# Expert-output scatter-add split over two DRAM accumulators, with a final merge

A Trainium2 kernel in raw Bass, reviewed for correctness before it was run.

## The reference

~~~python
import numpy as np
import jax
import jax.numpy as jnp
def _softmax(x, axis=-1):
    return jax.nn.softmax(x, axis=axis)
def _gelu(x):
    return jax.nn.gelu(x, approximate=True)
def _silu(x):
    return jax.nn.silu(x)
def _sigmoid(x):
    return jax.nn.sigmoid(x)
def _layernorm(x, axis=-1, eps=1e-05):
    m = jnp.mean(x, axis=axis, keepdims=True)
    v = jnp.var(x, axis=axis, keepdims=True)
    return (x - m) / jnp.sqrt(v + eps)
def _scatter_add(tgt, idx, src, axis=0):
    return tgt.at[idx].add(src)
def _segment_sum(src, seg, n):
    return jax.ops.segment_sum(src, seg, n)
kernel_name = 'mk_seq_preln_d1_jaxref_r8_72a439'
def setup_inputs(seed: int=0):
    np.random.seed(seed)
    _w = jnp.asarray
    def _L0_attn_setup():
        import jax, jax.numpy as jnp
        import numpy as np
        B, N, D = (4, 512, 128)
        H, F = (16, 128)
        HD = D // H
        key = jax.random.key(seed)
        k1, k2, k3, k4, k5 = jax.random.split(key, 5)
        x = jax.random.normal(k1, (B, N, D), dtype=jnp.float32)
        W_qkv = jax.random.normal(k2, (3 * D, D), dtype=jnp.float32) * np.sqrt(2.0 / D)
        proj = jax.random.normal(k3, (H, HD, F), dtype=jnp.float32) / np.sqrt(HD)
        W_out = jax.random.normal(k4, (D, D), dtype=jnp.float32) * np.sqrt(2.0 / D)
        b_out = jnp.zeros((D,), dtype=jnp.float32)
        return {'x': x, 'W_qkv': W_qkv, 'proj': proj, 'W_out': W_out, 'b_out': b_out}
    _L0_attn_in = _L0_attn_setup()
    def _L0_ffn_setup():
        import jax, jax.numpy as jnp
        import numpy as np
        EMBED_DIM = 128
        HIDDEN_DIM = 512
        NUM_EXPERTS = 8
        TOP_K = 2
        key = jax.random.key(seed)
        ks = jax.random.split(key, 4)
        std1 = float(np.sqrt(2.0 / EMBED_DIM))
        std2 = float(np.sqrt(2.0 / HIDDEN_DIM))
        x = jax.random.normal(ks[0], (1, 256, EMBED_DIM), dtype=jnp.float32)
        w_router = jax.random.normal(ks[1], (EMBED_DIM, NUM_EXPERTS), dtype=jnp.float32) * 0.02
        w1 = jax.random.normal(ks[2], (NUM_EXPERTS, EMBED_DIM, HIDDEN_DIM), dtype=jnp.float32) * std1
        b1 = jnp.zeros((NUM_EXPERTS, HIDDEN_DIM), dtype=jnp.float32)
        w2 = jax.random.normal(ks[3], (NUM_EXPERTS, HIDDEN_DIM, EMBED_DIM), dtype=jnp.float32) * std2
        b2 = jnp.zeros((NUM_EXPERTS, EMBED_DIM), dtype=jnp.float32)
        return {'x': x, 'w_router': w_router, 'w1': w1, 'b1': b1, 'w2': w2, 'b2': b2}
    _L0_ffn_in = _L0_ffn_setup()
    _d = {'L0_attn_x': _L0_attn_in['x'], 'L0_attn_W_qkv': _L0_attn_in['W_qkv'], 'L0_attn_proj': _L0_attn_in['proj'], 'L0_attn_W_out': _L0_attn_in['W_out'], 'L0_attn_b_out': _L0_attn_in['b_out'], 'L0_ffn_w_router': _L0_ffn_in['w_router'], 'L0_ffn_w1': _L0_ffn_in['w1'], 'L0_ffn_b1': _L0_ffn_in['b1'], 'L0_ffn_w2': _L0_ffn_in['w2'], 'L0_ffn_b2': _L0_ffn_in['b2']}
    _x0 = _d['L0_attn_x']
    _d['L0_attn_x'] = jax.random.normal(jax.random.fold_in(jax.random.key(seed), 1), (8, 256, 128), dtype=_x0.dtype)
    del _x0
    return _d
def reference(L0_attn_x, L0_attn_W_qkv, L0_attn_proj, L0_attn_W_out, L0_attn_b_out, L0_ffn_w_router, L0_ffn_w1, L0_ffn_b1, L0_ffn_w2, L0_ffn_b2):
    def _L0_attn_ref(x, W_qkv, proj, W_out, b_out):
        import jax, jax.numpy as jnp
        import numpy as np
        B, N, D = (4, 512, 128)
        H, F = (16, 128)
        HD = D // H
        b, n, d = x.shape
        qkv = x @ W_qkv.T
        q, k, v = jnp.split(qkv, 3, axis=-1)
        reshp = lambda t: t.reshape(b, n, H, HD).transpose(0, 2, 1, 3)
        q, k, v = (reshp(q), reshp(k), reshp(v))
        q_p = jax.nn.elu(jnp.einsum('bhnd,hdf->bhnf', q, proj)) + 1.0
        k_p = jax.nn.elu(jnp.einsum('bhnd,hdf->bhnf', k, proj)) + 1.0
        kv = jnp.einsum('bhnf,bhnd->bhfd', k_p, v)
        attn = jnp.einsum('bhnf,bhfd->bhnd', q_p, kv)
        k_sum = k_p.sum(axis=2)
        z = 1.0 / (jnp.einsum('bhnf,bhf->bhn', q_p, k_sum) + 1e-08)
        attn = attn * z[..., None]
        attn = attn.transpose(0, 2, 1, 3).reshape(b, n, d)
        return attn @ W_out.T + b_out
    def _L0_ffn_ref(x, w_router, w1, b1, w2, b2):
        import jax, jax.numpy as jnp
        import numpy as np
        EMBED_DIM = 128
        HIDDEN_DIM = 512
        NUM_EXPERTS = 8
        TOP_K = 2
        orig_shape = x.shape
        xf = x.reshape(-1, EMBED_DIM)
        logits = xf @ w_router
        probs = jax.nn.softmax(logits, axis=-1)
        topk_w, topk_idx = jax.lax.top_k(probs, TOP_K)
        mask = jax.nn.one_hot(topk_idx, NUM_EXPERTS, dtype=xf.dtype)
        weights = jnp.sum(topk_w[..., None] * mask, axis=1)
        h = jnp.einsum('te,ieh->tih', xf, w1) + b1
        h = jax.nn.gelu(h)
        out = jnp.einsum('tih,ihe->tie', h, w2) + b2
        out = jnp.sum(out * weights[..., None], axis=1)
        return out.reshape(orig_shape)
    x = L0_attn_x
    x = x + _L0_attn_ref(_layernorm(x, axis=-1), L0_attn_W_qkv, L0_attn_proj, L0_attn_W_out, L0_attn_b_out)
    x = x + _L0_ffn_ref(_layernorm(x, axis=-1), L0_ffn_w_router, L0_ffn_w1, L0_ffn_b1, L0_ffn_w2, L0_ffn_b2)
    return x
_drawn_inputs = setup_inputs
def setup_inputs(seed=0):
    import zlib
    import numpy as np
    out = dict(_drawn_inputs(seed))
    spreads = {'L0_attn_b_out': (0.0, 0.1), 'L0_ffn_b1': (0.0, 0.377), 'L0_ffn_b2': (0.0, 0.378)}
    factors = {}
    for name, (base, spread) in spreads.items():
        noise = np.random.default_rng([zlib.crc32(name.encode()), seed]).standard_normal(out[name].shape)
        drawn = base * np.exp(spread * noise) if base else spread * noise
        out[name] = jnp.asarray(drawn.astype(out[name].dtype))
    for name, factor in factors.items():
        out[name] = (out[name] * factor).astype(out[name].dtype)
    return out
~~~

## The kernel before

This version passed the check below.

Parts that the change does not touch are left out, as marked.

~~~python
import math
from contextlib import ExitStack
import concourse.bass as bass
from concourse import mybir
F32 = mybir.dt.float32
F32R = mybir.dt.float32r
BF16 = mybir.dt.bfloat16
U32 = mybir.dt.uint32
I32 = mybir.dt.int32
ALU = mybir.AluOpType
ACT = mybir.ActivationFunctionType
AX = mybir.AxisListType
P = 128
D = 128
B, N = 8, 256
T = B * N // P
TPB = N // P
H, HD, F = 16, 8, 128
G = 4
HG = H // G
KS = 97
U = 16
RING = 4
FR = 8
SLOT = 16
CH = 4
TC = T // CH
E, HID = 8, 512
C = HID // P
EPS = 1e-5
WARM_UP = 3
CONSTS = 5
RT = 4
NR = T // RT
ROW = 130
BT = 256
CAP = T * P + BT
NB = 23
TRASH = E * CAP
XG_ROWS = TRASH + BT
FAR = 1 << 20
XS = 6
WS = 4
YS = 4
GS = 3
GT = 512
TG = GT // P
NG = T // TG
CV = dict(expert=(0, E), base=(E, 2 * E), thr=(2 * E, 3 * E), one=(3 * E, 4 * E),
          blk=(4 * E, 4 * E + NB), blkrow=(4 * E + NB, 4 * E + 2 * NB))
CV_COLS = 4 * E + 2 * NB
def build(nc, x, wqkvT, proj3, woT, bout, wr, wcat, b1, b2, ident, upper, cvec, dest, xg, out):
    with ExitStack() as ctx:
        def sb(name, shape, dt=F32):
            return ctx.enter_context(nc.sbuf_tensor(name, shape, dt))
        def ps(name, shape):
            return ctx.enter_context(nc.psum_tensor(name, shape, F32))
        def sem(name):
            return ctx.enter_context(nc.semaphore(name))
        ident_s = sb("ident_s", [P, P])
        wqkvT_s = sb("wqkvT_s", [D, 3 * D])
        woT_s = sb("woT_s", [D, D])
        bout_s = sb("bout_s", [P, D])
        proj_st = sb("proj_st", [KS, H * F], F32R)
        wr_s = sb("wr_s", [D, E])
        w_raw = sb("w_raw", [P, 2, 2, HID])
        w1 = sb("w1", [P, E, 2, HID], F32R)
        w2 = sb("w2", [P, E, C, 2, D], F32R)
        b1_s = sb("b1_s", [P, E, C])
        b2_s = sb("b2_s", [E, D])
        upper_s = sb("upper_s", [P, P])
        upper_b = sb("upper_b", [P, P], BF16)
        ones_b = sb("ones_b", [P, P], BF16)
        cv = sb("cv", [P, CV_COLS])
        dest_s = sb("dest_s", [P, T], U32)
        fill = sb("fill", [P, 2, ROW])
        half_neg = sb("half_neg", [P, TC])
        warm = sb("warm", [P, 1])
        x_all = sb("x_all", [P, T, D])
        stats = sb("stats", [P, T, 6])
        mv = sb("mv", [P, T, 2])
        rstd = sb("rstd", [P, T])
        qk_hi = sb("qk_hi", [D, 2, T * P], F32R)
        qk_lo = sb("qk_lo", [D, 2, T * P], F32R)
        v_all = sb("v_all", [P, T, D])
        v_z = sb("v_z", [P, 2, TPB, H, 2 * SLOT])
        stack = sb("stack", [P, 2, G, 2, N], F32R)
        exps = sb("exps", [P, RING, 512])
        feats = sb("feats", [P, FR, 512])
        kvT = sb("kvT", [P, 2 * F])
        kv_z = sb("kv_z", [F, H, 2 * SLOT])
        atT = sb("atT", [P, 2 * N])
        rden = sb("rden", [P, TPB * H])
        attn = sb("attn", [P, TPB, D])
        attnT = sb("attnT", [D, N])
        stats2 = sb("stats2", [P, TPB, 6])
        mv2 = sb("mv2", [P, TPB, 2])
        rstd2 = sb("rstd2", [P, TPB])
        xn2 = sb("xn2", [P, 2, 2, RT, ROW])
        xn2T = sb("xn2T", [D, 2, N])
        lmax = sb("lmax", [P, T])
        ls = sb("ls", [P, T, E])
        lexp = sb("lexp", [P, T, E])
        lsum = sb("lsum", [P, T])
        top8 = sb("top8", [P, T, 8])
        etop = sb("etop", [P, T, 2])
        topi = sb("topi", [P, T, 8], U32)
        topf = sb("topf", [P, T, 2])
        chosen = sb("chosen", [P, T, 2, E])
        mask = sb("mask", [P, T, E], BF16)
        run = sb("run", [P, NR, E], BF16)
        part = sb("part", [P, E])
        rank_s = sb("rank_s", [P, RT, E])
        prod = sb("prod", [P, RT, 2, E])
        posf = sb("posf", [P, T, 2])
        posu = sb("posu", [P, T, 2], U32)
        nblk = sb("nblk", [P, E])
        upto = sb("upto", [P, E])
        eblk = sb("eblk", [P, NB])
        first = sb("first", [P, NB])
        rowf = sb("rowf", [P, NB])
        rowi = sb("rowi", [P, NB], I32)
        ei = sb("ei", [P, NB], I32)
        b1_blk = sb("b1_blk", [P, WS, C])
        endi = sb("endi", [P, E], I32)
# ... lines 126 to 140 left out
        over = of_spare(E * E).rearrange("p (e j) -> p e j", e=E)
        past = of_spare(NB * E).rearrange("p (k e) -> p k e", e=E)
        pastn = of_spare(NB * E).rearrange("p (k e) -> p k e", e=E)
        st_flat = stack[:].rearrange("p k g s n -> p (k g s n)")
        w1_slot = [st_flat[:, k * 2 * HID:(k + 1) * 2 * HID].rearrange("p (h n) -> p h n", h=2) for k in range(WS)]
# ... lines 146 to 153 left out
        x_lo = [lo_flat[:, 2 * GT * GS + BT * k:2 * GT * GS + BT * (k + 1)] for k in range(WS)]
        y_sum = [exps[:, k, 0:BT].rearrange("p (j d) -> p j d", d=D) for k in range(YS)]
        y_out = [exps[:, k, BT:2 * BT].rearrange("p (j d) -> p j d", d=D) for k in range(YS)]
        gate_T = exps[0:E]
        x_g = x_all[:].rearrange("p (g t) d -> p g (t d)", t=TG)
        x_b = x_all[:].rearrange("p (b j) d -> p b (j d)", j=TPB)
        def cvec_of(name):
# ... lines 161 to 200 left out
        kvz_sb = sem("kvz_sb")
        atT_sb = sem("atT_sb")
        atok_ps = sem("atok_ps")
        den_done = sem("den_done")
        rden_done = sem("rden_done")
        attn_done = sem("attn_done")
        attnT_ps = sem("attnT_ps")
        attnT_sb = sem("attnT_sb")
        y_mm = sem("y_mm")
        x1_done = sem("x1_done")
        l2_stats = sem("l2_stats")
        l2_mv = sem("l2_mv")
        l2_veps = sem("l2_veps")
        l2_rstd = sem("l2_rstd")
        l2_xn = sem("l2_xn")
        xn2T_ps = sem("xn2T_ps")
        xn2T_sb = sem("xn2T_sb")
        logit_mm = sem("logit_mm")
        whi_done = sem("whi_done")
        wlo_done = sem("wlo_done")
        ones_done = sem("ones_done")
        route = sem("route")
        shifted = sem("shifted")
        topped = sem("topped")
        lexp_done = sem("lexp_done")
        mask_done = sem("mask_done")
        rank_mm = sem("rank_mm")
        rank_done = sem("rank_done")
        pos_done = sem("pos_done")
        gates_done = sem("gates_done")
        run_done = sem("run_done")
        dest_set = sem("dest_set")
        xn2_twice = sem("xn2_twice")
        sent = [sem("sent_first"), sem("sent_second")]
        count_mm = sem("count_mm")
        list_done = sem("list_done")
        ends_done = sem("ends_done")
        fill_set = sem("fill_set")
        filled = sem("filled")
        base_in = sem("base_in")
        gate_done = sem("gate_done")
        gateT_ps = sem("gateT_ps")
        gateT_sb = sem("gateT_sb")
        bias_mm = sem("bias_mm")
        bias_done = sem("bias_done")
        w1_in = [sem(f"w1_in_{s}") for s in range(WS)]
        xg_in = [sem(f"xg_in_{s}") for s in range(XS)]
        xT_mm = sem("xT_mm")
        xhi_done = sem("xhi_done")
        xlo_done = sem("xlo_done")
        hid_mm = sem("hid_mm")
        gelu_done = sem("gelu_done")
        ghi_act = sem("ghi_act")
        ghi_dve = sem("ghi_dve")
        glo_done = sem("glo_done")
        down_mm = sem("down_mm")
        ysum_done = sem("ysum_done")
        yout_done = sem("yout_done")
        y_sent = [sem(f"y_sent_{s}") for s in range(YS)]
        stack_in = [sem("stack_in_even"), sem("stack_in_odd")]
        stack_first = [sem(f"stack_first_{g}") for g in range(G)]
        def xnT_bank(c):
            return x_ps if c % 2 == 0 else kv_ps
        def tiles_of(r):
            return r * RT, (r + 1) * RT
        block = ctx.enter_context(nc.Block())
        @block.sync
        def _(sp):
            xt = x.rearrange("(t p) d -> p t d", p=P)
            sp.dma_start(x_all[:, 0:TC, :], xt[:, 0:TC, :]).then_inc(x_in[0], 16)
            sp.dma_start(ident_s[:], ident).then_inc(first_in, 16)
            sp.dma_start(wqkvT_s[:], wqkvT).then_inc(first_in, 16)
            sp.dma_start(x_all[:, TC:2 * TC, :], xt[:, TC:2 * TC, :]).then_inc(x_in[1], 16)
            sp.dma_start(x_all[:, 2 * TC:T, :], xt[:, 2 * TC:T, :]).then_inc(x_in[2], 16)
            sp.dma_start(proj_raw, proj3).then_inc(projw_in, 16)
            for k in range(2):
                sp.dma_start(w_raw[:, k, :, :], wcat[k]).then_inc(w_in[k], 16)
            hi_v = qk_hi[:].bitcast(F32).rearrange("p s (b n) -> p s b n", n=N)
            lo_v = qk_lo[:].bitcast(F32).rearrange("p s (b n) -> p s b n", n=N)
            def stack_batch(b):
                k = b % 2
                for g in range(G):
                    there = stack_first[g] if b == 0 else stack_in[k]
                    rows = slice(32 * g, 32 * g + 32)
                    for at, src in ((0, hi_v), (32, lo_v), (64, hi_v)):
                        sp.dma_start(st_f[at:at + 32, k, g, :, :], src[rows, :, b, :]).then_inc(there, 16)
            sp.dma_start(woT_s[:], woT).then_inc(consts_in, 16)
            sp.dma_start(bout_s[:], bout).then_inc(consts_in, 16)
            sp.dma_start(wr_s[:], wr).then_inc(consts_in, 16)
            sp.dma_start(b1_s[:], b1).then_inc(consts_in, 16)
            sp.dma_start(b2_s[:], b2).then_inc(consts_in, 16)
            sp.dma_start(upper_s[:], upper).then_inc(route_in, 16)
            sp.dma_start(cv[:], cvec).then_inc(route_in, 16)
            sp.dma_start(dest_s[:], dest).then_inc(route_in, 16)
            sp.wait_ge(fill_set, 1)
            sp.dma_start(xg[TRASH:TRASH + BT, :].rearrange("(p j) w -> p j w", j=2), fill[:]).then_inc(filled, 16)
            sp.wait_ge(hi_done, 1)
            sp.wait_ge(lo_done, 1)
            stack_batch(0)
            stack_batch(1)
            for b in range(2, B):
                sp.wait_ge(feat_mm, (b - 1) * U)
                sp.wait_ge(hi_done, b // 2 + 1)
                sp.wait_ge(lo_done, b // 2 + 1)
                stack_batch(b)
                sp.wait_ge(wlo_done, 2 * (b - 1))
                sp.dma_start(w_raw[:, b % 2, :, :], wcat[b]).then_inc(w_in[b % 2], 16)
            sp.wait_ge(feat_mm, B * U)
            sp.wait_ge(ends_done, 1)
            sp.wait_ge(wlo_done, 2 * E)
            sp.wait_ge(vz_done, 2 * B)
            def w1_of(k):
                s = k % WS
                if k >= WS:
                    sp.wait_ge(hid_mm, C * (k - WS + 1))
                    sp.wait_ge(gelu_done, C * (k - WS + 1))
                e = sp.value_load(ei[0:1, k:k + 1], min_val=0, max_val=E - 1)
                sp.dma_start(w1_slot_f[s], w1_f[:, bass.ds(e, 1), :, :]).then_inc(w1_in[s], 16)
                sp.dma_start(b1_blk[:, s, :], b1_s[:, bass.ds(e, 1), :]).then_inc(w1_in[s], 16)
            def rows_of(k):
                s = k % XS
                if k >= XS:
                    sp.wait_ge(yout_done, 2 * (k - XS + 1))
                    sp.wait_ge(y_sent[(k - XS) % YS], 32 * ((k - XS) // YS + 1))
                row = sp.value_load(rowi[0:1, k:k + 1], min_val=0, max_val=TRASH)
                sp.dma_start(xgs[:, s, :, :], xg[bass.ds(row, BT), :].rearrange("(j p) w -> p j w", p=P)
                             ).then_inc(xg_in[s], 16)
            for e in range(E):
                row = sp.value_load(endi[0:1, e:e + 1], min_val=0, max_val=TRASH)
                sp.dma_start(xg[bass.ds(row, BT), :].rearrange("(p j) w -> p j w", j=2), fill[:]).then_inc(filled, 16)
            sp.wait_ge(list_done, 2)
            for k in range(2):
                w1_of(k)
            ov = out.rearrange("(t p) d -> p t d", p=P)
            sp.wait_ge(sent[0], 16 * T)
            sp.wait_ge(sent[1], 16 * T)
            sp.wait_ge(filled, 16 * (E + 1))
            for k in range(2):
                rows_of(k)
            sp.wait_ge(bias_done, NG)
            sp.dma_start(ov, x_all[:]).then_inc(base_in, 16)
            for k in range(2, WS):
                w1_of(k)
                rows_of(k)
            for k in range(WS, NB):
                rows_of(k)
                w1_of(k)
            sp.wait_ge(base_in, 16)
            for s in range(YS):
                sp.wait_ge(y_sent[s], 32 * ((NB - s + YS - 1) // YS))
        @block.gpsimd
        def _(pool):
            pool.memset(half_neg[:], -0.5).then_inc(pool_set, 1)
            pool.memset(fill[:], 0.0).then_inc(pool_set, 1)
            pool.wait_ge(pool_set, 2)
            pool.memset(proj_st[96:97, :].bitcast(F32), 1.0).then_inc(ones_set, 1)
            pool.wait_ge(ones_set, 1)
            pool.memset(fill[:].bitcast(U32)[:, :, D], FAR).then_inc(fill_set, 1)
            pool.wait_ge(fill_set, 1)
            for c in range(CH):
                ts = slice(c * TC, (c + 1) * TC)
                pool.wait_ge(ln_mv, TC * (c + 1))
                pool.tensor_scalar(rstd[:, ts], mv[:, ts, 1], EPS, None, ALU.add).then_inc(ln_veps, 1)
                pool.wait_ge(ln_veps, c + 1)
                pool.tensor_tensor(rstd[:, ts], rstd[:, ts], half_neg[:], ALU.pow).then_inc(ln_rstd, 1)
            pool.wait_ge(ln_rstd, CH)
            for k in range(2):
                pool.memset(st_f[96:97, k].rearrange("p g s n -> p (g s n)"), 1.0).then_inc(ones_set, 1)
                pool.wait_ge(ones_set, k + 2)
            pool.memset(v_z[:], 0.0).then_inc(pool_set, 1)
            pool.memset(kv_z[:], 0.0).then_inc(pool_set, 1)
            pool.wait_ge(pool_set, 4)
            ones_at = v_z[:].rearrange("p k j (s l h) c -> p l (k j s) h c", s=2, l=2)
            for l in range(2):
                pool.memset(ones_at[:, l, :, :, SLOT * l + HD], 1.0).then_inc(pool_set, 1)
            v_src = v_all[:].rearrange("p (b j) (s l h d) -> p b l (j s) h d", j=TPB, s=2, l=2, h=HG)
            def v_z_of(b):
                pool.wait_ge(v_done, b // 2 + 1)
                if b >= 2:
                    pool.wait_ge(feat_used, b * U - (2 * U - 8))
                dst = v_z[:, b % 2, :, :, :].rearrange("p j (s l h) c -> p l (j s) h c", s=2, l=2)
                for l in range(2):
                    pool.tensor_copy(dst[:, l, :, :, SLOT * l:SLOT * l + HD], v_src[:, b, l]).then_inc(vz_done, 1)
            def norm_of(b):
                pool.wait_ge(l2_mv, 2 * b + 2)
                pool.tensor_scalar(rstd2[:], mv2[:, :, 1], EPS, None, ALU.add).then_inc(l2_veps, 1)
                pool.wait_ge(l2_veps, b + 1)
                pool.tensor_tensor(rstd2[:], rstd2[:], half_neg[:, 0:TPB], ALU.pow).then_inc(l2_rstd, 1)
                pool.wait_ge(l2_rstd, b + 1)
                k, at = b // 2 % 2, TPB * (b % 2)
                if b >= 4:
                    pool.wait_ge(xn2T_ps, b - 3)
                    pool.wait_ge(xn2_twice, b - 3)
                    for c in range(2):
                        pool.wait_ge(sent[c], 16 * RT * (b // 2 - 1))
# ... lines 396 to 403 left out
                pool.wait_ge(whi_done, 2 * e + 2)
                pool.tensor_tensor(w1[:, e, 1, :], w_raw[:, e % 2, 0, :], w1_f[:, e, 0, :],
                                   ALU.subtract).then_inc(wlo_done, 1)
                pool.tensor_tensor(w2[:, e, :, 1, :], w_raw[:, e % 2, 1, :].rearrange("p (c d) -> p c d", d=D),
                                   w2[:, e, :, 0, :].bitcast(F32), ALU.subtract).then_inc(wlo_done, 1)
            def send(r, c):
                t0, t1 = tiles_of(r)
                pool.wait_ge(gates_done, r + 1)
                pool.wait_ge(pos_done, r + 1)
                pool.wait_ge(dest_set, 4 * (r + 1))
                if c:
                    pool.wait_ge(xn2_twice, 2 * (r + 1))
                else:
                    pool.wait_ge(l2_xn, t1)
                for t in range(t0, t1):
                    pool.indirect_dma_start(out=xg, out_offset=bass.IndirectOffsetOnAxis(posu[:, t, c:c + 1], 0),
                                            in_=xn2[:, r % 2, c, t - t0, :], in_offset=None, bounds_check=XG_ROWS - 1,
                                            oob_is_err=False).then_inc(sent[c], 16)
            v_z_of(0)
            for b in range(B):
                if b + 1 < B:
                    v_z_of(b + 1)
                if b >= 2:
                    norm_of(b - 2)
                if b == 0:
                    pool.wait_ge(consts_in, 16 * CONSTS)
                    pool.wait_ge(ln_xn, T)
                    pool.tensor_tensor(x_all[:], x_all[:],
                                       bout_s[:].rearrange("p (o d) -> p o d", o=1).to_broadcast((P, T, D)),
                                       ALU.add).then_inc(xb_done, 1)
                if b >= 4:
                    send((b - 4) // 2, b % 2)
                w_lo_of(b)
            norm_of(B - 2)
            send(NR - 2, 0)
            norm_of(B - 1)
            send(NR - 2, 1)
            send(NR - 1, 0)
            send(NR - 1, 1)
            pool.wait_ge(base_in, 16)
            for k in range(NB):
                s = k % YS
                if k:
                    pool.wait_ge(y_sent[(k - 1) % YS], 32 * ((k - 1) // YS + 1))
                for j in range(2):
                    pool.wait_ge(yout_done, 2 * k + j + 1)
                    pool.indirect_dma_start(out=out, out_offset=bass.IndirectOffsetOnAxis(
                        xgs_u[:, k % XS, j, D:D + 1], 0), in_=y_out[s][:, j, :], in_offset=None, bounds_check=T * P - 1,
                        oob_is_err=False, compute_op=ALU.add).then_inc(y_sent[s], 16)
        @block.vector
        def _(dve):
            def stats_of(c):
                for t in range(c * TC, (c + 1) * TC):
                    dve.bn_stats(stats[:, t, :], x_all[:, t, :]).then_inc(ln_stats, 1)
                dve.wait_ge(ln_stats, (c + 1) * TC)
                for t in range(c * TC, (c + 1) * TC):
                    dve.bn_aggr(mv[:, t, :], stats[:, t, :]).then_inc(ln_mv, 1)
            def norm_of(c):
                dve.wait_ge(ln_rstd, c + 1)
                if c >= 2:
                    dve.wait_ge(xnT_ps, c - 1)
                for j in range(TC):
                    t = c * TC + j
                    dve.tensor_scalar(xn[:, c % 2, j, :], x_all[:, t, :], mv[:, t, 0:1], rstd[:, t:t + 1],
                                      ALU.subtract, ALU.mult).then_inc(ln_xn, 1)
            def lo_of(c):
                dve.wait_ge(hi_done, c + 1)
                cs = slice(c * TC * P, (c + 1) * TC * P)
                dve.tensor_tensor(qk_lo[:, :, cs], feat_ps[:, 2 * (c % 2):2 * (c % 2) + 2, :],
                                  qk_hi[:, :, cs].bitcast(F32), ALU.subtract).then_inc(lo_done, 1)
            dve.memset(atT[:], 0.0).then_inc(zeros_set, 1)
            dve.memset(ones_b[:], 1.0).then_inc(ones_done, 1)
            dve.wait_ge(x_in[0], 16)
            stats_of(0)
            dve.wait_ge(x_in[1], 16)
            stats_of(1)
            norm_of(0)
            dve.wait_ge(x_in[2], 16)
            stats_of(2)
            norm_of(1)
            stats_of(3)
            norm_of(2)
            lo_of(0)
            norm_of(3)
            lo_of(1)
            dve.wait_ge(proj_split, 1)
            dve.tensor_tensor(proj_st[64:96, :], proj_raw[64:96, :], proj_st[64:96, :].bitcast(F32),
                              ALU.subtract).then_inc(proj_split, 1)
            lo_of(2)
            lo_of(3)
# ... lines 494 to 504 left out
            def den_of(b):
                dve.wait_ge(atok_ps, b + 1)
                dve.tensor_scalar(rden[:], by_head[:, :, HD], 1e-8, None, ALU.add).then_inc(den_done, 1)
            def rden_of(b):
                dve.wait_ge(den_done, b + 1)
                dve.reciprocal(rden[:], rden[:]).then_inc(rden_done, 1)
            def attn_of(b):
                dve.wait_ge(rden_done, b + 1)
                dve.tensor_tensor(attn[:].rearrange("p j (h d) -> p (j h) d", d=HD), by_head[:, :, 0:HD],
                                  rden[:].rearrange("p (t o) -> p t o", o=1).to_broadcast((P, TPB * H, HD)),
                                  ALU.mult).then_inc(attn_done, 1)
            def x1_of(b):
                dve.wait_ge(y_mm, b + 1)
                dve.tensor_tensor(x_b[:, b, :], mix_ps[:, 0:TPB * D], x_b[:, b, :], ALU.add).then_inc(x1_done, 1)
            steps = 0
            def link(ins):
# ... lines 521 to 525 left out
            def over_experts(a, n):
                return a.rearrange("p (t o) -> p t o", o=1).to_broadcast((P, n, E))
            def lmax_of(r):
                t0, t1 = tiles_of(r)
# ... lines 530 to 552 left out
            def chosen_of(r):
                t0, t1 = tiles_of(r)
                linked()
                en = cvec_of("expert").rearrange("p (o e) -> p o e", o=1).to_broadcast((P, 2 * RT, E))
                tf = topf[:, t0:t1, :].rearrange("p t (c o) -> p (t c) o", o=1).to_broadcast((P, 2 * RT, E))
                link(dve.tensor_tensor(chosen[:, t0:t1].rearrange("p t c e -> p (t c) e"), en, tf, ALU.is_equal))
            def mask_of(r):
                t0, t1 = tiles_of(r)
                linked()
                dve.tensor_tensor(mask[:, t0:t1, :], chosen[:, t0:t1, 0, :], chosen[:, t0:t1, 1, :],
                                  ALU.add).then_inc(mask_done, 1)
            def run_of(r):
                t0, t1 = tiles_of(r)
                dve.wait_ge(mask_done, r + 1)
                by_e = mask[:, t0:t1, :].rearrange("p t e -> p e t")
                link(dve.tensor_reduce(part[:], by_e, AX.X, ALU.add))
                linked()
                if r == 0:
                    dve.tensor_copy(run[:, 0, :], part[:]).then_inc(run_done, 1)
                else:
                    dve.wait_ge(run_done, r)
                    dve.tensor_tensor(run[:, r, :], run[:, r - 1, :], part[:], ALU.add).then_inc(run_done, 1)
            def rank_of(r):
                t0, t1 = tiles_of(r)
                dve.wait_ge(rank_mm, r + 1)
                base = cvec_of("base").rearrange("p (o e) -> p o e", o=1).to_broadcast((P, RT, E))
                dve.tensor_tensor(rank_s[:], rank_ps[:, t0:t1, :], base, ALU.add).then_inc(rank_done, 1)
            def prod_of(r):
                t0, t1 = tiles_of(r)
                dve.wait_ge(rank_done, r + 1)
                rank = rank_s[:].rearrange("p t (o e) -> p t o e", o=1).to_broadcast((P, RT, 2, E))
                link(dve.tensor_tensor(prod[:], chosen[:, t0:t1], rank, ALU.mult))
            def pos_of(r):
                t0, t1 = tiles_of(r)
                linked()
                link(dve.tensor_reduce(posf[:, t0:t1, :], prod[:], AX.X, ALU.add))
            def posu_of(r):
                t0, t1 = tiles_of(r)
                linked()
                dve.tensor_copy(posu[:, t0:t1, :], posf[:, t0:t1, :]).then_inc(pos_done, 1)
            def lsum_of(r):
                t0, t1 = tiles_of(r)
                dve.wait_ge(lexp_done, 2 * r + 2)
                link(dve.tensor_reduce(lsum[:, t0:t1], lexp[:, t0:t1, :], AX.X, ALU.add))
            def rsum_of(r):
                t0, t1 = tiles_of(r)
                linked()
                link(dve.reciprocal(lsum[:, t0:t1], lsum[:, t0:t1]))
            def gates_of(r):
                t0, t1 = tiles_of(r)
                linked()
                if r >= 2:
                    for c in range(2):
                        dve.wait_ge(sent[c], 16 * RT * (r - 1))
                rs = lsum[:, t0:t1].rearrange("p (t o) -> p t o", o=1).to_broadcast((P, RT, 2))
                dve.tensor_tensor(xn2[:, r % 2, :, :, D + 1].rearrange("p c t -> p t c"), etop[:, t0:t1, :], rs, ALU.mult).then_inc(gates_done, 1)
            before = {9: lmax_of, 10: shift_of, 11: top_of, 12: top_index_of, 13: topf_of, 14: chosen_of, 15: mask_of}
# ... lines 610 to 671 left out
            cnt = mix_ps[:, 0:E]
            thr = cvec_of("thr").rearrange("p (o j) -> p o j", o=1).to_broadcast((P, E, E))
            link(dve.tensor_tensor(over, cnt.rearrange("p (e o) -> p e o", o=1).to_broadcast((P, E, E)), thr,
                                   ALU.is_gt))
            dve.tensor_tensor(endi[:], cnt, cvec_of("base"), ALU.add).then_inc(ends_done, 1)
            linked()
            link(dve.tensor_reduce(nblk[:], over, AX.X, ALU.add))
            linked()
            link(dve.tensor_tensor_scan(upto[:], cvec_of("one"), nblk[:], 0.0, ALU.mult, ALU.add))
            linked()
            stop = upto[:].rearrange("p (o e) -> p o e", o=1).to_broadcast((P, NB, E))
            number = cvec_of("blk").rearrange("p (k o) -> p k o", o=1).to_broadcast((P, NB, E))
            link(dve.tensor_tensor(past, stop, number, ALU.is_le))
            linked()
            link(dve.tensor_reduce(eblk[:], past, AX.X, ALU.add))
            link(dve.tensor_tensor(pastn, past, stop, ALU.mult))
            linked()
# ... lines 689 to 691 left out
            link(dve.scalar_tensor_tensor(out=rowf[:], in0=first[:], scalar=-float(BT), in1=cvec_of("blkrow"),
                                          op0=ALU.mult, op1=ALU.add))
            linked()
            link(dve.scalar_tensor_tensor(out=rowf[:], in0=eblk[:], scalar=float(CAP), in1=rowf[:], op0=ALU.mult,
                                          op1=ALU.add))
            linked()
            dve.tensor_scalar(rowi[:], rowf[:], float(TRASH), None, ALU.min).then_inc(list_done, 1)
# ... lines 699 to 701 left out
            for g in range(NG):
                dve.wait_ge(bias_mm, g + 1)
                dve.tensor_tensor(x_g[:, g, :], feat_ps[:, g, :], x_g[:, g, :], ALU.add).then_inc(bias_done, 1)
            def x_lo_of(k):
                dve.wait_ge(xhi_done, k + 1)
# ... lines 707 to 722 left out
            def y_of(k):
                s = k % YS
                dve.wait_ge(ysum_done, 2 * k + 2)
                if k >= YS:
                    dve.wait_ge(y_sent[s], 32 * (k // YS))
                for j in range(2):
                    dve.scalar_tensor_tensor(out=y_out[s][:, j, :], in0=y_ps[k % 2][:, j, D:2 * D],
                                             scalar=xgs[:, k % XS, j, D + 1:D + 2], in1=y_sum[s][:, j, :],
                                             op0=ALU.mult, op1=ALU.add).then_inc(yout_done, 1)
            x_lo_of(0)
            x_lo_of(1)
            for k in range(NB):
                gel_hi_of(k)
                gel_lo_of(k, 0)
                if k + 2 < NB:
                    x_lo_of(k + 2)
                gel_lo_of(k, 1)
                if k >= 2:
                    y_of(k - 2)
            y_of(NB - 2)
            y_of(NB - 1)
        @block.scalar
        def _(act):
# ... lines 746 to 845 left out
            def y_hi_of(k):
                s = k % YS
                act.wait_ge(down_mm, k + 1)
                if k >= YS:
                    act.wait_ge(yout_done, 2 * (k - YS + 1))
                for j in range(2):
                    act.activation(y_sum[s][:, j, :], y_ps[k % 2][:, j, 0:D], ACT.Copy,
                                   scale=xgs[:, k % XS, j, D + 1:D + 2]).then_inc(ysum_done, 1)
            x_hi_of(0)
            x_hi_of(1)
            for k in range(NB):
                if k >= GS:
                    act.wait_ge(glo_done, 2 * (k - GS + 1))
                for c in range(C):
                    act.wait_ge(hid_mm, C * k + 2 * (c // 2) + 2)
                    half = slice((c % 2) * BT, (c % 2 + 1) * BT)
                    act.activation(gel[k % GS][:, c // 2, half], feat_ps[:, 2 * (k % 2) + c // 2, half],
                                   ACT.Gelu_apprx_tanh, bias=b1_blk[:, k % WS, c:c + 1]).then_inc(gelu_done, 1)
                if k + 2 < NB:
                    x_hi_of(k + 2)
                act.wait_ge(gelu_done, C * k + C)
# ... lines 867 to 869 left out
                if k >= 2:
                    y_hi_of(k - 2)
            y_hi_of(NB - 2)
            y_hi_of(NB - 1)
        @block.tensor
        def _(pe):
# ... lines 876 to 971 left out
            def ranks_of(r):
# ... lines 973 to 975 left out
                if r:
                    pe.wait_ge(run_done, r)
                    earlier = run[:, r - 1, :].rearrange("p (o e) -> p o e", o=1).to_broadcast((P, RT, E))
                    pe.matmul(rank_ps[:, t0:t1, :], ones_b[:], earlier, start=False, stop=False)
                for s in range(1, RT):
# ... lines 981 to 1051 left out
            for g in range(NG):
                if g >= 2:
                    pe.wait_ge(gateT_sb, g - 1)
                for t in range(TG):
                    mm = pe.transpose((kv_ps, at_ps)[g % 2][0:E, t * P:(t + 1) * P], gate[:, g * TG + t, :], ident_s[:])
                mm.then_inc(gateT_ps, 1)
            for g in range(NG):
                pe.wait_ge(gateT_sb, g + 1)
                for t in range(TG):
                    mm = pe.matmul(feat_ps[:, g, t * P:(t + 1) * P], gate_T[:, g, t * P:(t + 1) * P], b2_s[:],
                                   start=True, stop=True)
# ... lines 1063 to 1102 left out
            x_of(1)
            for k in range(NB):
                up(k)
                if k + 2 < NB:
                    x_of(k + 2)
                if k >= 2:
                    down(k - 2)
            down(NB - 2)
            down(NB - 1)
_OUT = (B, N, D)
def kernel(L0_attn_x, L0_attn_W_qkv, L0_attn_proj, L0_attn_W_out, L0_attn_b_out, L0_ffn_w_router,
           L0_ffn_w1, L0_ffn_b1, L0_ffn_w2, L0_ffn_b2):
    import numpy as np
    import concourse.bacc as bacc
    from concourse.bass_utils import run_bass_kernel_spmd
    proj = np.asarray(L0_attn_proj)
    proj3 = np.zeros((3, HG, HD, G, HG, F), proj.dtype)
    for j in range(HG):
        proj3[:, j, :, :, j, :] = proj.reshape(G, HG, HD, F)[:, j].transpose(1, 0, 2)
    w1 = np.asarray(L0_ffn_w1)
    w2 = np.asarray(L0_ffn_w2).reshape(E, C, P, D).transpose(0, 2, 1, 3).reshape(E, P, C * D)
    cvec = np.zeros((P, CV_COLS), np.float32)
    for name, row in (("expert", np.arange(E)), ("base", CAP * np.arange(E)), ("thr", BT * np.arange(E)),
                      ("one", np.ones(E)), ("blk", np.arange(NB)), ("blkrow", BT * np.arange(NB))):
        cvec[:, CV[name][0]:CV[name][1]] = row
    dest = (np.arange(P)[:, None] + P * np.arange(T)[None, :]).astype(np.uint32)
    arrays = {
        "x": np.asarray(L0_attn_x).reshape(T * P, D),
        "wqkvT": np.asarray(L0_attn_W_qkv).T,
        "proj3": proj3.reshape(96, H * F),
        "woT": np.asarray(L0_attn_W_out).T.reshape(2, 2, HG, HD, D).transpose(0, 2, 1, 3, 4).reshape(D, D),
        "bout": np.tile(np.asarray(L0_attn_b_out).reshape(1, D), (P, 1)),
        "wr": np.asarray(L0_ffn_w_router),
        "wcat": np.stack([w1, w2], axis=2),
        "b1": np.asarray(L0_ffn_b1).reshape(E, C, P).transpose(2, 0, 1),
        "b2": np.asarray(L0_ffn_b2),
        "ident": np.eye(P, dtype=np.float32),
        "upper": np.triu(np.ones((P, P), np.float32), 1),
        "cvec": cvec,
        "dest": dest,
    }
    arrays = {k: np.ascontiguousarray(v) for k, v in arrays.items()}
    nc = bacc.Bacc("TRN2", target_bir_lowering=False, num_devices=1)
    args = [nc.dram_tensor(k, v.shape, mybir.dt.from_np(v.dtype), kind="ExternalInput").ap() for k, v in arrays.items()]
    out = nc.dram_tensor("out", (T * P, D), F32, kind="ExternalOutput").ap()
    xg = nc.dram_tensor("xg", (XG_ROWS, ROW), F32, kind="Internal").ap()
    build(nc, *args, xg, out)
    r = run_bass_kernel_spmd(nc, [arrays], core_ids=[0])
    return r.results[0]["out"].reshape(B, N, D)
~~~

## The change

The serial chain of accumulating scatters at the end of the MoE layer is loosened. Even blocks still add into `out`; odd blocks add into a zeroed DRAM tensor `odd`, so two consecutive blocks can be in flight without sharing destination bytes. Each block waits only for the block two before it. When all blocks have landed, one accumulating DMA adds `odd` into `out`.

~~~diff
--- before.py
+++ after.py
@@ -48,9 +48,9 @@
 NG = T // TG
 CV = dict(expert=(0, E), base=(E, 2 * E), thr=(2 * E, 3 * E), one=(3 * E, 4 * E),
           blk=(4 * E, 4 * E + NB), blkrow=(4 * E + NB, 4 * E + 2 * NB))
 CV_COLS = 4 * E + 2 * NB
-def build(nc, x, wqkvT, proj3, woT, bout, wr, wcat, b1, b2, ident, upper, cvec, dest, xg, out):
+def build(nc, x, wqkvT, proj3, woT, bout, wr, wcat, b1, b2, ident, upper, cvec, dest, xg, odd, out):
     with ExitStack() as ctx:
         def sb(name, shape, dt=F32):
             return ctx.enter_context(nc.sbuf_tensor(name, shape, dt))
         def ps(name, shape):
@@ -73,8 +73,9 @@
         ones_b = sb("ones_b", [P, P], BF16)
         cv = sb("cv", [P, CV_COLS])
         dest_s = sb("dest_s", [P, T], U32)
         fill = sb("fill", [P, 2, ROW])
+        zero_row = sb("zero_row", [P, D])
         half_neg = sb("half_neg", [P, TC])
         warm = sb("warm", [P, 1])
         x_all = sb("x_all", [P, T, D])
         stats = sb("stats", [P, T, 6])
@@ -237,8 +238,11 @@
         ends_done = sem("ends_done")
         fill_set = sem("fill_set")
         filled = sem("filled")
         base_in = sem("base_in")
+        zeros_in = sem("zeros_in")
+        zero_set = sem("zero_set")
+        merged = sem("merged")
         gate_done = sem("gate_done")
         gateT_ps = sem("gateT_ps")
         gateT_sb = sem("gateT_sb")
         bias_mm = sem("bias_mm")
@@ -304,8 +308,11 @@
                 sp.wait_ge(lo_done, b // 2 + 1)
                 stack_batch(b)
                 sp.wait_ge(wlo_done, 2 * (b - 1))
                 sp.dma_start(w_raw[:, b % 2, :, :], wcat[b]).then_inc(w_in[b % 2], 16)
+            sp.wait_ge(zero_set, 1)
+            sp.dma_start(odd.rearrange("(p t) d -> p t d", p=P), zero_row[:].rearrange("p (o d) -> p o d", o=1)
+                         .to_broadcast((P, T, D))).then_inc(zeros_in, 16)
             sp.wait_ge(feat_mm, B * U)
             sp.wait_ge(ends_done, 1)
             sp.wait_ge(wlo_done, 2 * E)
             sp.wait_ge(vz_done, 2 * B)
@@ -344,15 +351,18 @@
                 rows_of(k)
             for k in range(WS, NB):
                 rows_of(k)
                 w1_of(k)
+            sp.wait_ge(merged, 16)
             sp.wait_ge(base_in, 16)
+            sp.wait_ge(zeros_in, 16)
             for s in range(YS):
                 sp.wait_ge(y_sent[s], 32 * ((NB - s + YS - 1) // YS))
         @block.gpsimd
         def _(pool):
             pool.memset(half_neg[:], -0.5).then_inc(pool_set, 1)
             pool.memset(fill[:], 0.0).then_inc(pool_set, 1)
+            pool.memset(zero_row[:], 0.0).then_inc(zero_set, 1)
             pool.wait_ge(pool_set, 2)
             pool.memset(proj_st[96:97, :].bitcast(F32), 1.0).then_inc(ones_set, 1)
             pool.wait_ge(ones_set, 1)
             pool.memset(fill[:].bitcast(U32)[:, :, D], FAR).then_inc(fill_set, 1)
@@ -440,17 +450,22 @@
             send(NR - 2, 1)
             send(NR - 1, 0)
             send(NR - 1, 1)
             pool.wait_ge(base_in, 16)
+            pool.wait_ge(zeros_in, 16)
             for k in range(NB):
                 s = k % YS
-                if k:
-                    pool.wait_ge(y_sent[(k - 1) % YS], 32 * ((k - 1) // YS + 1))
+                if k >= 2:
+                    pool.wait_ge(y_sent[(k - 2) % YS], 32 * ((k - 2) // YS + 1))
                 for j in range(2):
                     pool.wait_ge(yout_done, 2 * k + j + 1)
-                    pool.indirect_dma_start(out=out, out_offset=bass.IndirectOffsetOnAxis(
+                    pool.indirect_dma_start(out=(out, odd)[k % 2], out_offset=bass.IndirectOffsetOnAxis(
                         xgs_u[:, k % XS, j, D:D + 1], 0), in_=y_out[s][:, j, :], in_offset=None, bounds_check=T * P - 1,
                         oob_is_err=False, compute_op=ALU.add).then_inc(y_sent[s], 16)
+            for s in range(YS):
+                pool.wait_ge(y_sent[s], 32 * ((NB - s + YS - 1) // YS))
+            pool.dma_start(out.rearrange("(q t) d -> q (t d)", t=TG), odd.rearrange("(q t) d -> q (t d)", t=TG),
+                           accum_op=ALU.add, max_dma_last_dim=4096).then_inc(merged, 16)
         @block.vector
         def _(dve):
             def stats_of(c):
                 for t in range(c * TC, (c + 1) * TC):
@@ -1144,8 +1159,9 @@
     arrays = {k: np.ascontiguousarray(v) for k, v in arrays.items()}
     nc = bacc.Bacc("TRN2", target_bir_lowering=False, num_devices=1)
     args = [nc.dram_tensor(k, v.shape, mybir.dt.from_np(v.dtype), kind="ExternalInput").ap() for k, v in arrays.items()]
     out = nc.dram_tensor("out", (T * P, D), F32, kind="ExternalOutput").ap()
+    odd = nc.dram_tensor("odd", (T * P, D), F32, kind="Internal").ap()
     xg = nc.dram_tensor("xg", (XG_ROWS, ROW), F32, kind="Internal").ap()
-    build(nc, *args, xg, out)
+    build(nc, *args, xg, odd, out)
     r = run_bass_kernel_spmd(nc, [arrays], core_ids=[0])
     return r.results[0]["out"].reshape(B, N, D)
~~~

## The check

The check is the build for the chip, then a run in the instruction-level simulator with its race detector on. The run must end, and the outputs must be finite and agree with the reference within bounds. The ways it can end:

A. it passes
B. a data race: two accesses to the same memory (SBUF, PSUM or DRAM) that nothing orders, a PSUM bank conflict among them
C. a semaphore race: a wait that different increments can meet, or an increment or clear that is not ordered with a wait and can change what the wait sees
D. deadlock or hang: instructions wait on each other for ever, whether the build finds the cycle, the simulator stops, or the run times out
E. NaN or inf turns up in an output or on the way
F. wrong values: finite, but they differ from the reference by more than the check allows
G. a read of memory that was never written or still holds another tile's data, or an access out of bounds
H. the build refuses the kernel: no space, an operand or instruction that the hardware rules do not allow, or a check of the builder such as low-precision accumulation
I. the chip stops the program with an error

## The review, before the run

**Scatter ordering.** The old loop waited for block k-1 because two blocks may hold the same token, and an accumulate that overlaps another on the same bytes loses an addition. The DMA page of the Trainium skill says nothing holds the bytes between the read and the write. The new destination is `(out, odd)[k % 2]`, and the wait is on `y_sent[(k - 2) % YS]` at `32 * ((k - 2) // YS + 1)`. Blocks k and k-2 share a tensor and are ordered. Blocks k and k-1 use different tensors. The two `j` DMAs of one block still overlap, as before. They hold rows of one expert, where a token occurs at most once, and `FAR` rows fall to the bounds check.

**`y_sent` counts.** Each block adds 2 × 16 = 32 to slot k % 4. Block k-4 uses the same semaphore as block k, and its wait stands before block k-2, so a later block cannot fill an earlier count. With NB = 23 the final totals are:
- s=0: 26//4 = 6 blocks (0, 4, ..., 20).
- s=1: 25//4 = 6 blocks.
- s=2: 24//4 = 6 blocks.
- s=3: 23//4 = 5 blocks (3, ..., 19).

The new waits on `pool` and the old ones on `sp` match these totals.

**Buffers that leaned on the chain.**
- `y_out[s]`: `y_of(k)` waits `y_sent[s]` at `32 * (k // YS)`, so block k-4 has left. Safe.
- `xgs` slot k % 6: `rows_of` waits directly for `yout_done` and for `y_sent` of block k-6, which covers the index reads. Safe.
- `y_sum`: guarded by `yout_done`, untouched.

**Zeroing `odd`.** `pool.memset(zero_row[:], 0.0)` raises `zero_set`, and `sp` waits for it before the DMA. The destination `(p t) d -> p t d` is [128, 16, 128], which covers all 2048 rows once. Only the source repeats, with step 0. `pool.wait_ge(zeros_in, 16)` stands before the first scatter. No NaN can be read from `odd`. The `pool_set` counts do not change, because the new memset has its own semaphore.

**Merge.** `pool` waits for all four `y_sent` totals, having already waited for `base_in` and `zeros_in`. Both tensors are therefore settled before `accum_op=ALU.add` reads them. The issue is from GpSimd, the only side that may accumulate in a DMA. Both views are [512, 512] over 2048 rows of 128 floats, so element order agrees. Each view row is 2048 bytes. `sp.wait_ge(merged, 16)` keeps the program alive until it lands.

**Deadlock.** The `zero_row` memset precedes every wait on `pool`. The zero DMA is issued before the `sp` work that releases `base_in`. The merge needs only block completions, and `sp` needs `merged` only after its last `w1_of`. No cycle.

**Space.** `zero_row` costs 512 bytes per partition. The visible allocations add up to 209,808 bytes before it, or about 210,000 with small padding. The SBUF page of the Trainium skill gives about 208 KiB usable, which is 212,992. About 2.9 KB was free, so 512 bytes fit unless the hidden declarations are more than about 2.4 KB. The visible helpers there (`of_spare`, `st_flat`, `exps` slices) are views. Three more semaphores stay below the 256 on the core, of which some are reserved.

**Numerics.** Every term is still added once in fp32; only the order of the additions changes.

**Least trusted place.** The DRAM-to-DRAM accumulate with `max_dma_last_dim=4096`. Both sides are fully contiguous, so the builder may merge and split them again. If 4096 counts bytes, a piece is 1024 fp32 values; if it counts elements, a piece could pass the 2048-element limit that the DMA page of the Trainium skill gives for the inline adder. The [512, 512] view itself has 512-element rows. SBUF space comes second.

A 86%, B 3%, C 1%, D 1%, E 0.5%, F 2%, G 0.5%, H 5%, I 1%

Forecast: A

## The result

The version failed with a data race.

~~~text
RaceCondition: Serialization hazard (Pool instruction with Q7 core 6 writing SBUF partitions 96-111 then Pool instruction with Q7 core 0 writing SBUF partitions 96-111): the earlier instruction is Pool instruction #7 and engine Pool is only synchronized with Pool instructions through #6 when the current instruction issues; two Q7 cores both reading, or both writing, the same 16 SBUF partitions at the same time can corrupt data and hang the Pool engine (seen on trn2 hardware). Make the Pool engine wait for the earlier instruction's completion before it issues the current one.
Earlier instruction:
I-1256 :  PL Memset out=[dt.float32@zero_row_set:[[128, 128], [1, 128]]] mode=Const constant=0  update:S[zero_set]++1
Current instruction:
I-1258 :  PL Memset wait:S[pool_set]>=2 out=[dt.float32@proj_st_set+196608:[[2048, 1], [1, 2048]]] mode=Const constant=1065353216  update:S[ones_set]++1
~~~

## The repair

A later version passed the same check. Against the failing version:

~~~diff
--- before.py
+++ after.py
@@ -356,18 +356,19 @@
             sp.wait_ge(base_in, 16)
             sp.wait_ge(zeros_in, 16)
             for s in range(YS):
                 sp.wait_ge(y_sent[s], 32 * ((NB - s + YS - 1) // YS))
         @block.gpsimd
         def _(pool):
             pool.memset(half_neg[:], -0.5).then_inc(pool_set, 1)
             pool.memset(fill[:], 0.0).then_inc(pool_set, 1)
             pool.memset(zero_row[:], 0.0).then_inc(zero_set, 1)
+            pool.wait_ge(zero_set, 1)
             pool.wait_ge(pool_set, 2)
             pool.memset(proj_st[96:97, :].bitcast(F32), 1.0).then_inc(ones_set, 1)
             pool.wait_ge(ones_set, 1)
             pool.memset(fill[:].bitcast(U32)[:, :, D], FAR).then_inc(fill_set, 1)
             pool.wait_ge(fill_set, 1)
             for c in range(CH):
                 ts = slice(c * TC, (c + 1) * TC)
                 pool.wait_ge(ln_mv, TC * (c + 1))
                 pool.tensor_scalar(rstd[:, ts], mv[:, ts, 1], EPS, None, ALU.add).then_inc(ln_veps, 1)
~~~

## Why

The fault is where the new memset stands in the `pool` stream and what it signals:

`pool.memset(half_neg[:], -0.5).then_inc(pool_set, 1)`
`pool.memset(fill[:], 0.0).then_inc(pool_set, 1)`
`pool.memset(zero_row[:], 0.0).then_inc(zero_set, 1)`
`pool.wait_ge(pool_set, 2)`
`pool.memset(proj_st[96:97, :].bitcast(F32), 1.0).then_inc(ones_set, 1)`

Before the change, `pool_set` was 2 only when both full-width memsets were complete. The narrow memset at partition 96 therefore started with no Pool instruction outstanding. The change puts a third full-width memset before the wait but gives it `zero_set`. The wait for 2 is still met by `half_neg` and `fill` alone, and says nothing of `zero_row`. The only wait for `zero_set` is on `sp`.

The message states this. The earlier instruction is the memset of `zero_row`, Pool instruction #7. The current one is the memset of `proj_st` with `wait:S[pool_set]>=2`. At its issue Pool is synchronized only through #6.

The two write different tensors, so no byte is shared. The conflict is over partitions and Q7 cores. In the 128-partition memset, core 6 writes partitions 96-111. The one-partition memset at 96 is carried by core 0, according to the message. The queue issues them in order, but nothing makes core 0 wait for core 6. Two cores may then write the same 16 partitions at once. The likely reason for core 0 is that an instruction's cores are counted from its start partition; the message does not say so.

The first three memsets raise no such report among themselves. All three cover all 128 partitions, so each group of 16 stays with one core.

The repair is one line, `pool.wait_ge(zero_set, 1)`, after the new memset and before the one of `proj_st`. `zero_set` reaches 1 when the `zero_row` memset completes, so Pool is now synchronized through it. This orders the two instructions and removes the overlap itself; it does not merely quiet the check. It cannot block: the producer stands just before the wait and waits for nothing. The wait on `sp` for the same value is not disturbed, because nothing lowers the semaphore.

Raising `zero_row` on `pool_set` should also work if `pool.wait_ge(pool_set, 2)` became 3, the later wait for 4 became 5, any wait on `pool_set` in the lines left out that counts past 2 rose by one, and `sp` waited for `pool_set` at 3. That is not run.

The split scatters, `y_sent[(k - 2) % YS]`, the zeroing DMA and the merge with `accum_op=ALU.add` have nothing to do with this failure. They are unchanged in the repaired version, which passed.

The evidence does not settle which bytes would be damaged, or how often the two memsets would overlap in time.

## On a chip

Probably harmful: the tool message says two Q7 cores writing the same 16 partitions at once can corrupt data and hang the Pool engine, and that this was seen on trn2 hardware. Whether these two memsets would overlap in time on a chip is not run.

## The review in hindsight

The review passed over the fault in this step: "The `pool_set` counts do not change, because the new memset has its own semaphore." It checked that the old count could still be reached, and took that as safety. It did not ask what the old wait had guaranteed: that every earlier Pool instruction was complete before the one at partition 96. Behind the last memset that the old wait counts, and with a semaphore of its own, the new memset was outside that guarantee.

Its deadlock line, "The `zero_row` memset precedes every wait on `pool`", also noticed the position but used it only to exclude a cycle. The review traced `zero_row` to its reader on `sp` and never paired it with its next neighbour on the same engine, with which it shares no bytes.

The code gave a hint. `pool.wait_ge(ones_set, 1)` separates the `proj_st` memset from a memset of `fill`, two tensors with no data in common. The narrow memsets of `st_f[96:97, k]` are likewise fenced by waits on `ln_rstd` and `ones_set`. Waits without a data reason, around instructions whose partition range differs, point to a rule about the engine itself.

The work on `y_sent`, the zeroing, the merge and the space was borne out by the repaired version passing. The place it trusted least, the accumulating DMA, was not at fault.

## What to carry to other kernels

When an instruction is added to the Pool stream of a hand-synchronized kernel, compare its partition range with those of the Pool instructions, before and after it, that no wait separates from it, even where they touch different tensors. If one of them starts at another partition, different Q7 cores may handle the same 16 partitions, and if both read or both write them, Pool must wait for the earlier instruction's completion. A count that other instructions alone can reach does not by itself cover a newly inserted instruction that stands behind the last of them, even one that stands before the wait in the code.
